# A change to a kernel

A Trainium2 kernel in raw Bass for eight cores. Each change is traced through the code before it is run; then its result is given, and at the end why.

## The inputs

From the reference program:

~~~python
kernel_name = 'mk_conv_seq_d4_conv_nhwc192_r2_8e08f4'
~~~

The reference program's inputs, by name, type and shape, before any split over the cores:

~~~text
x: float32 [16, 56, 56, 96]
L0_conv_norm1_gamma: float32 [96]
L0_conv_norm1_beta: float32 [96]
L0_conv_qkv_w: float32 [96, 288]
L0_conv_qkv_b: float32 [288]
L0_conv_proj_w: float32 [96, 96]
L0_conv_proj_b: float32 [96]
L0_conv_rel_bias_table: float32 [225, 6]
L0_conv_norm2_gamma: float32 [96]
L0_conv_norm2_beta: float32 [96]
L0_conv_mlp_w1: float32 [96, 384]
L0_conv_mlp_b1: float32 [384]
L0_conv_mlp_w2: float32 [384, 96]
L0_conv_mlp_b2: float32 [96]
L1_conv_W1: float32 [32, 96]
L1_conv_b1: float32 [32]
L1_conv_W2: float32 [32, 32]
L1_conv_b2: float32 [32]
L1_conv_mask_token: float32 [8, 32]
L1_conv_Wh: float32 [9216, 32]
L1_conv_bh: float32 [9216]
L1_conv_Wd: float32 [32, 96]
L1_conv_bd: float32 [32]
L1_conv_Wu: float32 [96, 32]
L1_conv_bu: float32 [96]
L2_conv_W1: float32 [32, 96]
L2_conv_b1: float32 [32]
L2_conv_W2: float32 [32, 32]
L2_conv_b2: float32 [32]
L2_conv_mask_token: float32 [8, 32]
L2_conv_Wh: float32 [9216, 32]
L2_conv_bh: float32 [9216]
L2_conv_Wd: float32 [32, 96]
L2_conv_bd: float32 [32]
L2_conv_Wu: float32 [96, 32]
L2_conv_bu: float32 [96]
L3_conv_norm1_g: float32 [96]
L3_conv_norm1_b: float32 [96]
L3_conv_qkv_w: float32 [96, 288]
L3_conv_qkv_b: float32 [288]
L3_conv_rpb_table: float32 [169, 6]
L3_conv_proj_w: float32 [96, 96]
L3_conv_proj_b: float32 [96]
L3_conv_norm2_g: float32 [96]
L3_conv_norm2_b: float32 [96]
L3_conv_fc1_w: float32 [96, 384]
L3_conv_fc1_b: float32 [384]
L3_conv_fc2_w: float32 [384, 96]
L3_conv_fc2_b: float32 [96]
~~~

## The kernel

This version passes the check below. Parts that the changes do not touch are left out, as marked.

~~~python
from contextlib import ExitStack
import math
import numpy as np
import concourse.bass as bass
import concourse.mybir as mybir
F32 = mybir.dt.float32
ALU = mybir.AluOpType
ACT = mybir.ActivationFunctionType
AX = mybir.AxisListType
CORES = 8
P = 128
C = 96
BATCH, SIDE = 16, 56
IMAGES = BATCH // CORES
HEADS = 6
HEAD_DIM = C // HEADS
HIDDEN = 4 * C
SLOTS = HEADS // 2
TILES = 4
SLOT = 64
LN_EPS = 1e-5
DMA = 16
HALO = 3
# ... lines 24 to 36 stand in the diff
    def tiles(self, j):
        return min(TILES, self.windows - TILES * j)
    def place(self, j, t):
        row, col = divmod(self.order[TILES * j + t], self.across)
        return row * self.window, col * self.window
    def runs(self, j):
        kinds = [self.kind_of_window(self.order[TILES * j + t]) for t in range(self.tiles(j))]
        cuts = [0] + [t for t in range(1, len(kinds)) if kinds[t] != kinds[t - 1]] + [len(kinds)]
        return [(kinds[a], a, b) for a, b in zip(cuts, cuts[1:])]
# ... lines 46 to 52 left out
class Constants:
    def __init__(self, nc, ctx):
        self.ident = ctx.enter_context(nc.sbuf_tensor("ident", [P, P], F32))
        self.ones = ctx.enter_context(nc.sbuf_tensor("ones", [P, 512], F32))
        self.minus_half = ctx.enter_context(nc.sbuf_tensor("minus_half", [P, 2, TILES], F32))
        self.cleared = nc.alloc_semaphore("ident_cleared")
    def make(self, pool):
        pool.memset(self.ident[:, :], 0.0).then_inc(self.cleared, 1)
# ... lines 61 to 65 left out
class SwinWeights:
    def __init__(self, nc, ctx, name, shape, w):
        self.shape, self.w = shape, w
        window, tokens = shape.window, shape.tokens
        def sb(label, dims):
            return ctx.enter_context(nc.sbuf_tensor(f"{name}_{label}", dims, F32))
        def sem(label):
            return nc.alloc_semaphore(f"{name}_{label}")
        self.head_mask = sb("head_mask", [C, 2])
        self.wqkv = sb("wqkv", [P, 3 * C])
        self.wproj = sb("wproj", [P, C])
        self.w1 = sb("w1", [P, HIDDEN])
        self.w2 = sb("w2", [P, HIDDEN // P, C])
        self.b2 = sb("b2", [2 * tokens, C])
        self.gamma = sb("gamma", [C, 2])
        self.beta_row = sb("beta_row", [C, 2, C + 1])
        self.bias_in = sb("bias_in", [C + 1, HIDDEN + 3 * C])
        self.table = sb("table", [window, HEADS, 2 * window - 1, window])
        self.rel_raw = sb("rel_raw", [SLOT, HEADS, SLOT])
        self.unreverse = sb("unreverse", [SLOT, 2, SLOT])
        self.mask = sb("mask", [P, 3, SLOT])
        self.rel = sb("rel", [P, 4, HEADS, SLOT])
        self.loaded, self.table_loaded, self.rel_loaded = sem("loaded"), sem("table_loaded"), sem("rel_loaded")
        self.zeroed, self.cleared, self.unreverse_done = sem("zeroed"), sem("cleared"), sem("unreverse_done")
        self.beta1_done, self.beta2_done, self.rel_ordered = sem("beta1_done"), sem("beta2_done"), sem("rel_ordered")
        self.folded = sem("folded")
        self.qkv_loaded = sem("qkv_loaded")
        self.qkv_parts = [
            (self.wqkv[0:C, :], w["qkv_w"]), (self.beta_row[:, 0, C:C + 1], w["beta1"]),
            (self.bias_in[C:C + 1, HIDDEN:], w["qkv_b"]), (self.gamma[:, 0:1], w["gamma1"]),
        ]
        self.parts = [
            (self.head_mask[:, :], w["head_mask"]), (self.w1[0:C, :], w["w1"]),
            (self.bias_in[C:C + 1, 0:HIDDEN], w["b1"]), (self.beta_row[:, 1, C:C + 1], w["beta2"]),
            (self.mask[:, :, :], w["mask"]), (self.gamma[:, 1:2], w["gamma2"]),
            (self.wproj[0:C, :], w["proj_w"]), (self.w2[:, :, :], w["w2"].rearrange("(j p) c -> p j c", p=P)),
            (self.wproj[C:C + 1, :], w["proj_b"]), (self.b2[:, :], w["b2"].to_broadcast([2 * tokens, C])),
        ]
    def load_table(self, eng):
        window, width = self.shape.window, 2 * self.shape.window - 1
        eng.dma_start(self.table[:, :, :, :].rearrange("x h r b -> x (h r) b"),
                      bass.AP(self.w["table"].tensor, 0, [[1, window], [width, HEADS * width], [1, window]])
                      ).then_inc(self.table_loaded, DMA)
    def load_qkv(self, eng, parts):
        eng.wait_ge(self.zeroed, 2)
        for dst, src in parts:
            eng.dma_start(dst, src).then_inc(self.qkv_loaded, DMA)
    def load(self, eng, parts):
        eng.wait_ge(self.zeroed, 2)
        for dst, src in parts:
            eng.dma_start(dst, src).then_inc(self.loaded, DMA)
    def load_rel(self, eng):
        window = self.shape.window
        eng.wait_ge(self.zeroed, 2)
        eng.wait_ge(self.table_loaded, DMA)
        for y in range(window):
            eng.dma_start(self.rel_raw[y * window:(y + 1) * window, :, 0:self.shape.tokens],
                          self.table[:, :, y:y + window, :].rearrange("x h a b -> x h (a b)")
                          ).then_inc(self.rel_loaded, DMA)
# ... lines 125 to 134 left out
    def fold_beta1(self, pe, bank1):
        pe.wait_ge(self.qkv_loaded, DMA * len(self.qkv_parts))
        pe.matmul(bank1[0:C + 1, 0:3 * C], self.beta_row[:, 0, :], self.wqkv[0:C, :], start=True, stop=True
                  ).then_inc(self.beta1_done, 1)
    def fold_beta2(self, pe, bank2):
        pe.wait_ge(self.loaded, DMA * len(self.parts))
        pe.matmul(bank2[0:C + 1, 0:HIDDEN], self.beta_row[:, 1, :], self.w1[0:C, :], start=True, stop=True
                  ).then_inc(self.beta2_done, 1)
    def order_rel(self, pe, bank):
        pe.wait_ge(self.unreverse_done, 1)
        pe.wait_ge(self.rel_loaded, DMA * self.shape.window)
# ... lines 146 to 148 left out
    def fold1(self, dve, bank1):
        dve.wait_ge(self.qkv_loaded, DMA * len(self.qkv_parts))
        dve.wait_ge(self.beta1_done, 1)
        dve.tensor_tensor(self.wqkv[C:C + 1, :], bank1[C:C + 1, 0:3 * C], self.bias_in[C:C + 1, HIDDEN:], ALU.add)
        dve.tensor_scalar(self.wqkv[0:C, :], self.wqkv[0:C, :], self.gamma[:, 0:1], None, ALU.mult
                          ).then_inc(self.folded, 1)
    def fold2(self, dve, bank2):
        dve.wait_ge(self.loaded, DMA * len(self.parts))
        dve.wait_ge(self.beta2_done, 1)
        dve.tensor_tensor(self.w1[C:C + 1, :], bank2[C:C + 1, 0:HIDDEN], self.bias_in[C:C + 1, 0:HIDDEN], ALU.add)
        dve.tensor_scalar(self.w1[0:C, :], self.w1[0:C, :], self.gamma[:, 1:2], None, ALU.mult
                          ).then_inc(self.folded, 1)
    def add_masks(self, dve, bank):
# ... lines 162 to 164 left out
        for kind in range(1, 4):
            last = dve.tensor_tensor(self.rel[:, kind, :, :], ordered,
                                     self.mask[:, kind - 1:kind, :].to_broadcast([P, HEADS, SLOT]), ALU.add)
        last.then_inc(self.folded, 1)
def fill_halo(pool, image, i, done):
    whole = image[0:C, i]
    pool.tensor_copy(whole[:, 0:SIDE, SIDE:WIDE], whole[:, 0:SIDE, 0:HALO]).then_inc(done, 1)
    pool.wait_ge(done, 2 * i + 1)
    pool.tensor_copy(whole[:, SIDE:WIDE, :], whole[:, 0:HALO, :]).then_inc(done, 1)
class Stage:
    def __init__(self, done, count):
        self.done, self.count = done, count
    def wait_for(self, eng):
        eng.wait_ge(self.done, self.count)
class SwinBuffers:
    def __init__(self, nc, ctx, name, shape, from_image):
        def sb(label, dims):
            return ctx.enter_context(nc.sbuf_tensor(f"{name}_{label}", dims, F32))
        N, TOKENS = shape.tokens, 2 * shape.tokens
        self.x_wide = sb("x_all", [P, shape.windows, C])
        self.x_all = self.x_wide[0:TOKENS]
        self.x_t = [sb(f"x_t{i}", [C, TILES, 2, N]) for i in range(2)] if from_image else None
        self.y = [sb(f"y{i}", [TOKENS, TILES, C]) for i in range(2)]
        self.stats = sb("stats", [TOKENS, 2, TILES, 6])
        self.moments = sb("moments", [TOKENS, 6, 2, TILES])
        self.rstd = sb("rstd", [TOKENS, 2, TILES])
        self.xn1, self.xn2 = (sb(f"xn{i}", [TOKENS, TILES, C]) for i in (1, 2))
        self.xn1_t = sb("xn1_t", [P, TILES, 2, SLOT])
        self.xn2_t, self.att_t = (sb(f"{s}_t", [P, TILES, 2, N]) for s in ("xn2", "att"))
        self.q_t = sb("q_t", [C, TILES, 2, SLOT])
        self.k_t = sb("k_t", [C, 2, TILES, 2, N])
        self.v_pair = [sb(f"v_pair{i}", [P, TILES, 2, SLOTS, 2 * HEAD_DIM + 2]) for i in range(2)]
        self.prob = [sb(f"prob{i}", [P, TILES, 2, SLOT]) for i in range(SLOTS)]
        self.row_max = sb("row_max", [P, SLOTS, TILES * 2])
        self.prob_t = [sb(f"prob_t{i}", [P, TILES, 2, SLOT]) for i in range(SLOTS)]
        self.inv_sum = sb("inv_sum", [P, TILES, HEADS])
        self.att = sb("att", [P, TILES, C])
        self.hid_t = sb("hid_t", [P, HIDDEN // P, TILES, 2, N])
        self.pads_done = nc.alloc_semaphore(f"{name}_pads_done")
# ... lines 204 to 218 left out
def swin_block(nc, block, banks, name, weights, buffers, consts, x_in, image, y_out, later, before):
    shape = weights.shape
    ident, minus_half, ones = consts.ident, consts.minus_half, consts.ones
    wqkv, wproj, w1, w2, b2 = weights.wqkv, weights.wproj, weights.w1, weights.w2, weights.b2
    rel, head_mask = weights.rel, weights.head_mask
    N, QUADS = shape.tokens, shape.quads
    WS = shape.window
    KEYS = 2 * SLOT
    TOKENS = 2 * N
    CHUNKS_OF_HIDDEN = HIDDEN // P
# ... lines 229 to 234 stand in the diff
        return nc.alloc_semaphore(f"{name}_{label}")
    x_all, x_t, y, xn1 = buffers.x_all, buffers.x_t, buffers.y, buffers.xn1
    stats, moments, rstd = buffers.stats, buffers.moments, buffers.rstd
# ... lines 238 to 268 left out
    LOADS = [(0, 1), (1, 5), (5, QUADS)]
# ... lines 270 to 274 left out
        sem(s) for s in ("stats_done", "sums_done", "mean_done", "var_done", "rstd_done"))
# ... lines 276 to 290 left out
    if to_image:
        y_taken, y_placed = sem("y_taken"), sem("y_placed")
    y_stored = [sem(f"y_stored{i}") for i in range(2)] if not to_image else None
    @block.sync
    def _(sp):
        def load_x(n):
            windows = slice(TILES * LOADS[n][0], min(TILES * LOADS[n][1], shape.windows))
            sp.dma_start(x_all[:, windows, :], x_in[:, windows, :]).then_inc(x_loaded[n], DMA)
# ... lines 299 to 307 left out
        if not to_image:
            for j in range(QUADS):
                n = shape.tiles(j)
                sp.wait_ge(y_done, j + 1)
                sp.dma_start(y_out[:, TILES * j:TILES * j + n, :], y[j % 2][:, 0:n, :]
                             ).then_inc(y_stored[j % 2], DMA)
            for i in range(2):
                sp.wait_ge(y_stored[i], DMA * len(range(i, QUADS, 2)))
    @block.tensor
    def _(pe):
        def transpose_quad(out, tiles, rows, n):
            for t in range(n):
                last = pe.transpose(out[0:C, t * rows:(t + 1) * rows], tiles[:, t, :], ident[0:rows, 0:rows])
            return last
        def halves(tokens, t):
            if FULL:
                return [(slice(SLOT * img, SLOT * (img + 1)), tokens[:, t, img, :]) for img in range(2)]
# ... lines 325 to 330 stand in the diff
                last = pe.transpose(x_ps[0:TOKENS, t, :], x_t[j % 2][:, t, :, :].rearrange("c i n -> c (i n)"),
                                    ident[0:C, 0:C])
            last.then_inc(x_taken, 1)
        def take_y(j):
            pe.wait_ge(y_done, j + 1)
            if j < FINAL:
                pe.wait_ge(gelu_done, 3 * (j + 1) + 2)
            else:
                pe.wait_ge(y_placed, j)
            transpose_quad(y_bank, y[j % 2], TOKENS, shape.tiles(j)).then_inc(y_taken, 1)
# ... lines 341 to 347 left out
        def key(j):
# ... lines 349 to 352 left out
            elif not from_image:
                pe.wait_ge(weights.folded, 1)
# ... lines 355 to 382 left out
        def attend(j, s):
# ... lines 384 to 388 left out
            elif s == 2 and j > 2 and to_image:
                pe.wait_ge(y_placed, j - 2)
# ... lines 391 to 404 left out
        def att_transposed(j):
            pe.wait_ge(att_done, j + 1)
            if j == MASKS_AT + 1:
                later.wait_for_masks(pe)
            if from_image:
                pe.wait_ge(x_copied, min(j + 4, QUADS))
# ... lines 411 to 422 left out
        def hidden(j, i):
            n = shape.tiles(j)
            if i == 0:
                pe.wait_ge(xn2_t_copied, j + 1)
                if j == 0 and not from_image:
                    pe.wait_ge(weights.folded, 3)
            elif i == 1:
                if j + 2 <= FINAL:
                    pe.wait_ge(s_added, SLOTS * (j + 2) + 1)
                elif j == FINAL and to_image:
                    pe.wait_ge(y_placed, j - 1)
# ... lines 434 to 451 left out
        def step(k):
            placed, earlier, prev, here, after, further, ahead = (
                0 <= k + n < QUADS for n in (-3, -2, -1, 0, 1, 2, 3))
            if k < 0 and (k > -3 or not from_image):
                keep_warm(2, banks[1])
            if k == -1:
                before.wait_for_all(pe)
            if placed and to_image and k <= QUADS:
                take_y(k - 3)
# ... lines 461 to 470 stand in the diff
                query(k + 1)
            if ahead and from_image:
                take_x(k + 3)
            if k == -3:
                before.finish_up(pe)
            if here:
                attend(k, 1)
                attend(k, 2)
                for s in range(SLOTS):
# ... lines 480 to 485 stand in the diff
                else:
                    weights.order_rel(pe, banks[4])
                    weights.fold_beta2(pe, banks[6])
# ... lines 489 to 498 left out
            if prev:
                hidden(k - 1, 2)
            if here:
# ... lines 502 to 511 stand in the diff
        if not from_image:
            pe.wait_ge(consts.cleared, 2)
            keep_warm(2, banks[1])
            weights.fold_beta1(pe, banks[0])
        swin_steps(shape, step)
    @block.scalar
    def _(act):
# ... lines 519 to 526 left out
        def key_copy(j):
# ... lines 528 to 531 left out
            if j == 0 and not from_image:
                act.wait_ge(weights.loaded, DMA * len(weights.parts))
# ... lines 534 to 561 left out
        def step(k):
            prev, here, after, further = (0 <= k + n < QUADS for n in (-1, 0, 1, 2))
            if after:
# ... lines 565 to 570 stand in the diff
            if prev:
                gelu(k - 1, 1)
            if further:
# ... lines 574 to 579 stand in the diff
                key_copy(k + 2)
            if after:
# ... lines 582 to 591 left out
    def _(pool):
# ... lines 593 to 624 left out
        def add_b2(j):
            pool.wait_ge(xn2_done, j + 1)
            if j == 0 and not from_image:
                pool.wait_ge(weights.loaded, DMA * len(weights.parts))
# ... lines 629 to 631 left out
        def step(k):
            earlier, prev, here, further, ahead = (0 <= k + n < QUADS for n in (-2, -1, 0, 2, 3))
            if earlier:
                add_b2(k - 2)
            if ahead and from_image:
                if k == -3:
                    pool.wait_ge(pads_done, 4)
                    before.wait_for_top(pool)
# ... lines 640 to 651 left out
            if k == 0 and from_image:
                before.wait_for_all(pool)
# ... lines 654 to 657 left out
        if not from_image:
            weights.clear(pool)
            consts.make(pool)
            pool.wait_ge(consts.cleared, 2)
        swin_steps(shape, step)
    @block.vector
    def _(dve):
# ... lines 665 to 710 left out
        def wait_for_x(j):
            if from_image:
                dve.wait_ge(x_copied, j + 1)
            elif j in [first for first, _ in LOADS]:
                dve.wait_ge(x_loaded[[first for first, _ in LOADS].index(j)], DMA)
# ... lines 716 to 726 left out
        def add_bias(j, s):
            dve.wait_ge(s_done, j + 1)
            for kind, a, b in shape.runs(j):
                bias = rel[:, kind, 2 * s:2 * s + 2, 0:N].unsqueeze(1).to_broadcast([P, b - a, 2, N])
# ... lines 731 to 751 left out
        def finish(j):
            n = shape.tiles(j)
            dve.wait_ge(mlp_done, j + 1)
            dve.wait_ge(b2_added, j + 1)
            if j > 1 and not to_image:
                dve.wait_ge(y_stored[j % 2], DMA * (j // 2))
            dve.tensor_tensor(y[j % 2][:, 0:n, :], mlp_ps[0:TOKENS, 0:n, :], tokens_of(j), ALU.add
                              ).then_inc(y_done, 1)
        def place_y(j):
            n = shape.tiles(j)
            dve.wait_ge(y_taken, j + 1)
            for t in range(n):
                row, col = shape.place(j, t)
                window = by_token(y_bank, n)[0:C, t].rearrange("c i (r x) -> c i r x", r=WS)
# ... lines 766 to 769 left out
            last.then_inc(y_placed, 1)
        def step(k):
            placed, earlier, prev, here, after, further, ahead = (
# ... lines 773 to 780 left out
            if k == -2:
                before.finish_adds(dve)
            if from_image and k + 2 in range(EARLY):
                normalise1(k + 2)
            if placed and to_image:
# ... lines 786 to 795 stand in the diff
                attention_out(k)
            if k == -1 and not from_image:
                weights.add_masks(dve, banks[4])
                dve.wait_ge(weights.folded, 2)
            if after:
                add_bias(k + 1, 0)
            if k == -1 and not from_image:
# ... lines 803 to 810 stand in the diff
            buffers.pad_ones(dve)
            norm_stats(-2)
            buffers.pad_zeros(dve)
            buffers.pad_sums(dve)
            weights.fold1(dve, banks[0])
# ... lines 816 to 819 left out
DOWN = 32
MASKS = 8
TAPS = 3
LAYERS = 2
# ... lines 824 to 826 left out
UNIT_ROWS = 7
UNIT = UNIT_ROWS * SIDE
GROUP = P // DOWN
HALVES = 2
# ... lines 831 to 835 left out
BANKS_OF_TURNS = -(-TURNS // TURNS_OF_BANK)
# ... lines 837 to 841 left out
class ConvWeights:
    def __init__(self, nc, ctx, w):
        def sb(label, dims):
            return ctx.enter_context(nc.sbuf_tensor(f"conv_{label}", dims, F32))
        self.w_front = sb("w_front", [C, LAYERS, 2, DOWN])
        self.b_front = sb("b_front", [P, LAYERS, 2])
# ... lines 848 to 851 left out
        self.w_hyper = sb("w_hyper", [OUTPUTS, LAYERS, OUTPUTS, FEATURES])
        self.w_up = sb("w_up", [P, LAYERS, C])
        self.b_up = sb("b_up", [C, LAYERS])
        self.down = [sb(f"down{i}", [OUTPUTS, PADDED, PADDED]) for i in range(IMAGES)]
        self.front = sb("front", [P, IMAGES, HALVES, UNIT_ROWS, PADDED])
# ... lines 857 to 861 left out
        self.unit_columns = sb("unit_columns", [P, GROUP])
        self.w_logits = sb("w_logits", [P, LAYERS, GROUP, MASKS])
        self.loaded, self.hyper_loaded = nc.alloc_semaphore("conv_loaded"), nc.alloc_semaphore("conv_hyper_loaded")
        self.repeated, self.blocks_done = nc.alloc_semaphore("conv_repeated"), nc.alloc_semaphore("conv_blocks_done")
        self.columns_copied = nc.alloc_semaphore("conv_columns_copied")
        self.parts, self.hyper_parts = [], []
# ... lines 868 to 883 left out
    def load(self, eng):
        for dst, src in self.parts:
            eng.dma_start(dst, src).then_inc(self.loaded, DMA)
        for dst, src in self.hyper_parts:
            eng.dma_start(dst, src).then_inc(self.hyper_loaded, DMA)
    def repeat(self, dve, ident):
# ... lines 890 to 896 left out
        dve.wait_ge(self.loaded, DMA * len(self.parts))
        dve.tensor_scalar(self.b2_sum[...], self.b2_sum[...], float(MASKS), None, ALU.mult)
    def blocks_on_pe(self, pe, bank, ident):
        pe.wait_ge(self.repeated, 1)
        pe.wait_ge(self.loaded, DMA * len(self.parts))
        same_mask = self.same_mask[...].rearrange("p b u m -> p (b u m)")
        same_unit = self.same_unit[...].rearrange("p q c m -> p (q c m)")
        unit_rows = self.unit_rows[...].rearrange("p c k -> p (c k)")
        pe.matmul(bank[:, 0:P], same_mask, same_mask, start=True, stop=True)
        pe.matmul(bank[:, P:2 * P], same_unit, unit_rows, start=True, stop=True)
        pe.matmul(bank[:, 2 * P:2 * P + GROUP], unit_rows, ident[0:GROUP, 0:GROUP], start=True, stop=True)
        for n in range(LAYERS):
            first = 2 * P + GROUP + n * MASKS
            last = pe.matmul(bank[:, first:first + MASKS], self.w2_rows[:, n].rearrange("j c k -> j (c k)"),
                             self.tokens[:, n, :], start=True, stop=True)
        last.then_inc(self.blocks_done, 1)
    def blocks_on_dve(self, dve, bank):
        dve.wait_ge(self.blocks_done, 1)
        dve.tensor_copy(self.unit_columns[:, :], bank[:, 2 * P:2 * P + GROUP]).then_inc(self.columns_copied, 1)
        dve.tensor_copy(self.mask_sums[:, :], bank[:, 0:P])
        dve.tensor_copy(self.unit_blocks[:, :], bank[:, P:2 * P])
        dve.wait_ge(self.columns_copied, 1)
        first = 2 * P + GROUP
        dve.tensor_tensor(
            self.w_logits[...],
# ... lines 922 to 930 stand in the diff
        self.conv.clear_borders(pool, image)
    def load(self, sp):
        self.conv.load(sp)
        self.last.load_table(sp)
        self.last.load_qkv(sp, self.last.qkv_parts)
        self.last.load(sp, self.last.parts)
        self.last.load_rel(sp)
    def repeat(self, dve):
        self.conv.repeat(dve, self.consts.ident)
    def order_rel(self, pe, bank):
        self.last.order_rel(pe, bank)
    def add_masks(self, dve, bank):
        dve.wait_ge(self.last.loaded, DMA * len(self.last.parts))
# ... lines 944 to 957 stand in the diff
    def finish_up(self, pe):
        self.up(pe, LAYERS - 1, *self.final)
    def finish_adds(self, dve):
        self.add_up(dve, LAYERS - 1, *self.final)
    def wait_for_top(self, pool):
        pool.wait_ge(self.up_added, ADDS * (LAYERS - 1) + IMAGES * GROUP)
    def wait_for_all(self, eng):
        eng.wait_ge(self.up_added, ADDS * LAYERS)
class Nothing:
    def clear(self, pool):
        pass
    def clear_borders(self, pool, image):
        pass
    def load(self, sp):
        pass
    def repeat(self, dve):
        pass
    def order_rel(self, pe, bank):
        pass
    def add_masks(self, dve, bank):
# ... lines 978 to 986 stand in the diff
    def finish_adds(self, dve):
        pass
    def wait_for_top(self, pool):
# ... lines 990 to 1005 stand in the diff
        used[0] += size
        return spare[:, used[0] - size:used[0]]
    wh_t = borrow(TURNS, OUTPUTS).rearrange("p (i o) -> p i o", o=OUTPUTS)
# ... lines 1009 to 1015 stand in the diff
    minus_top = sb("minus_top", [P, 1])
    row_sum = sb("row_sum", [P, 1])
# ... lines 1018 to 1031 stand in the diff
    exp_done = sem("exp_done")
    weight_spread, pooled_done, features_done, mwf_done = (
        sem(s) for s in ("weight_spread", "pooled_done", "features_done", "mwf_done"))
    wh_turned, wh_copied = sem("wh_turned"), sem("wh_copied")
    mwf_cleared, hyper_done = sem("mwf_cleared"), sem("hyper_done")
# ... lines 1037 to 1044 stand in the diff
        return [(b, g) for b in range(IMAGES) for g in range(HALVES)]
    def use_of(n, b, g):
        return IMAGES * HALVES * n + order(n).index((b, g))
    def up(pe, n, b, g):
        use = use_of(n, b, g)
        pe.wait_ge(mid_done, use + 1)
        for c in range(GROUP):
            if use > 0:
                pe.wait_ge(up_added, GROUP * (use - 1) + c + 1)
            pe.matmul(unit_ps[c][0:C, 0:UNIT], w_up[group(c), n, :], mid[group(c), b, g, :],
                      start=True, stop=True).then_inc(up_done, 1)
    def add_up(dve, n, b, g):
        use = use_of(n, b, g)
        for c in range(GROUP):
            dve.wait_ge(up_done, GROUP * use + c + 1)
            first = UNIT_ROWS * (GROUP * g + c)
            rows = image[0:C, b, first:first + UNIT_ROWS, 0:SIDE]
            dve.scalar_tensor_tensor(rows, unit_ps[c][0:C, 0:UNIT].rearrange("c (r x) -> c r x", r=UNIT_ROWS),
                                     b_up[:, n:n + 1], rows, ALU.add, ALU.add).then_inc(up_added, 1)
    def turns(j):
        return range(TURNS_OF_BANK * j, min(TURNS_OF_BANK * (j + 1), TURNS))
    def group(c):
        return slice(c * DOWN, (c + 1) * DOWN)
# ... lines 1068 to 1074 stand in the diff
                    start = (UNIT_ROWS * (c + GROUP * 0) + TAPS - 1 - g) * PADDED
                    sp.dma_start(flat[group(g), start:start + UNIT_ROWS * PADDED],
                                 front[group(c), b, 0, :, :].rearrange("p y x -> p (y x)")
                                 ).then_inc(down_loaded[b], DMA)
        for n in range(LAYERS):
            for b in range(IMAGES):
# ... lines 1081 to 1102 stand in the diff
                for h in range(HALVES):
                    last = pe.matmul(logit_ps[group(HALVES * b + h), 0:UNIT],
                                     weights.w_logits[:, n].rearrange("p c m -> p (c m)"), relu[:, b, h, :],
                                     start=True, stop=True)
            last.then_inc(softmax_pe, 1)
        def turn_max(n):
            pe.wait_ge(softmax_dve, steps_to(SOFTMAX_DVE, "row_max", n))
            pe.wait_ge(front_done, IMAGES * HALVES * (n + 1))
            pe.transpose(max_t_ps, row_max[:, :], ident[:, :]).then_inc(softmax_pe, 1)
# ... lines 1112 to 1115 left out
        def add_sums(n):
            pe.wait_ge(exp_done, n + 1)
            pe.matmul(sum_ps, weights.mask_sums[:, :], row_sum[:, :], start=True, stop=True).then_inc(softmax_pe, 1)
# ... lines 1119 to 1130 left out
        def turn_hyper(n, j):
            use = BANKS_OF_TURNS * n + j
            if use == 0:
                pe.wait_ge(weights.hyper_loaded, DMA * LAYERS)
            if j > 1:
                pe.wait_ge(wh_copied, use - 1)
# ... lines 1137 to 1158 left out
        def convolve(n, b, g):
            use = use_of(n, b, g)
            if b == g == 0:
                pe.wait_ge(w_conv_done, n + 1)
            if g == 0:
                pe.wait_ge(down_loaded[b], DMA * SHIFTS * (n + 1))
                pe.wait_ge(lower_loaded[b], DMA * SHIFTS * (n + 1))
            if use > 1:
                pe.wait_ge(mid_done, use - 1)
            for k in range(TAPS):
                for c in range(GROUP):
                    first = UNIT_ROWS * (GROUP * g + c) + 1
# ... lines 1171 to 1174 left out
        def layer(n):
# ... lines 1176 to 1179 left out
            add_sums(n)
            turn_hyper(n, 2)
            spread_weight(n)
# ... lines 1183 to 1188 stand in the diff
            convolve(n, *first)
            convolve(n, *second)
            up(pe, n, *first)
            convolve(n, *third)
            up(pe, n, *second)
# ... lines 1194 to 1228 stand in the diff
                           accum_out=row_sum[:, :]).then_inc(exp_done, 1)
        def copy_hyper(n, j):
            act.wait_ge(wh_turned, BANKS_OF_TURNS * n + j + 1)
# ... lines 1232 to 1240 left out
                           ).then_inc(hyper_copied[1], 1)
        def convolved(n, b, g):
            use = use_of(n, b, g)
# ... lines 1244 to 1252 stand in the diff
            copy_filters(n)
            for b, g in order(n):
                convolved(n, b, g)
# ... lines 1256 to 1262 stand in the diff
                    start = (UNIT_ROWS * (c + GROUP * 1) + TAPS - 1 - g) * PADDED
                    pool.dma_start(flat[group(g), start:start + UNIT_ROWS * PADDED],
                                 front[group(c), b, 1, :, :].rearrange("p y x -> p (y x)")
                                 ).then_inc(lower_loaded[b], DMA)
        for n in range(LAYERS):
# ... lines 1268 to 1273 left out
    def _(dve):
        def statistics(n):
            dve.wait_ge(softmax_pe, steps_to(SOFTMAX_PE, "logits", n))
            dve.tensor_reduce(row_max[:, :], logit_ps[:, 0:UNIT], AX.X, ALU.max).then_inc(softmax_dve, 1)
# ... lines 1278 to 1298 left out
        def weights_of(n):
# ... lines 1300 to 1311 left out
            for i in range(HALVES):
                outputs = slice(i * JS * GROUP * GROUP, (i + 1) * JS * GROUP * GROUP)
                turned = unit_ps[HALVES + i][0:OUTPUTS, 0:JS * P].rearrange("p (a s) -> p a s", s=DOWN)
                bias = w_hyper[:, n, outputs, DOWN].rearrange("p (a c) -> p a c", c=GROUP)
                for b in range(IMAGES):
                    last = dve.tensor_tensor(w_conv[:, b, outputs].rearrange("p (a c) -> p a c", c=GROUP),
                                             turned[:, :, b * GROUP:(b + 1) * GROUP], bias, ALU.add)
            last.then_inc(w_conv_done, 1)
        dve.memset(mwf[:, :], 0.0).then_inc(mwf_cleared, 1)
        for n in range(LAYERS):
# ... lines 1322 to 1333 stand in the diff
        consts = Constants(nc, ctx)
        first = SwinWeights(nc, ctx, "first", SWINS[0], swin_weights[0])
# ... lines 1336 to 1348 stand in the diff
    x = np.roll(x, (-shape.shift, -shape.shift), axis=(1, 2))
    x = x.reshape(IMAGES, across, n, across, n, C).transpose(0, 2, 4, 1, 3, 5)
    return x.reshape(IMAGES * shape.tokens, shape.windows, C)[:, shape.order]
def from_windows(y, shape):
    n, across = shape.window, shape.across
    y = y[:, np.argsort(shape.order)].reshape(IMAGES, n, n, across, across, C).transpose(0, 3, 1, 4, 2, 5)
    return np.roll(y.reshape(IMAGES, SIDE, SIDE, C), (shape.shift, shape.shift), axis=(1, 2))
def swin_constants(shape):
    n, across, tokens = shape.window, shape.across, shape.tokens
    region = np.zeros((SIDE, SIDE), np.float32)
    parts = (slice(0, -n), slice(-n, -shape.shift), slice(-shape.shift, None))
# ... lines 1360 to 1364 left out
    for kind, window in enumerate((across - 1, (across - 1) * across, shape.windows - 1)):
# ... lines 1366 to 1370 left out
def swin_arrays(shape, gamma1, beta1, qkv_w, qkv_b, proj_w, proj_b, table, gamma2, beta2, w1, b1, w2, b2):
    heads = [*range(0, HEADS, 2), *range(1, HEADS, 2)]
    order = [*range(2 * C)] + [2 * C + h * HEAD_DIM + d for h in heads for d in range(HEAD_DIM)]
# ... lines 1374 to 1402 left out
    for layer, shape in SWINS.items():
# ... lines 1404 to 1412 left out
    last = SWINS[3]
# ... lines 1414 to 1419 left out
~~~

## The check

Each version is built for the chip and then run in the instruction-level simulator with its race detector on. The run must end, and the outputs must be finite and agree with the reference within bounds. A version can fail by a data race, a semaphore race, a deadlock, NaN or inf, wrong values, a read of memory that it has not written, or a refusal by the build. The simulator fills memory that was never written with NaN and refuses most reads of bytes that still belong to an earlier tile.

## Change 1, to the kernel above

~~~diff
--- before.py
+++ after.py
@@ -24,13 +24,16 @@
 WIDE = SIDE + HALO
 WARM = 256
 class SwinShape:
-    def __init__(self, window, shift):
+    def __init__(self, window, shift, inner_first=None):
         self.window, self.shift = window, shift
         self.tokens = window * window
         self.across = SIDE // window
         self.windows = self.across ** 2
         self.quads = -(-self.windows // TILES)
-        self.order = sorted(range(self.windows), key=self.kind_of_window)
+        by_kind = sorted(range(self.windows), key=self.kind_of_window)
+        inner = [w for w in by_kind if self.kind_of_window(w) == 0]
+        edge = [w for w in by_kind if self.kind_of_window(w) > 0]
+        self.order = inner[:inner_first] + edge + inner[len(inner[:inner_first]):]
     def kind_of_window(self, window):
         row, col = divmod(window, self.across)
         return int(col == self.across - 1) + 2 * int(row == self.across - 1)
@@ -229,6 +232,7 @@
     FINAL = QUADS - 1
     MASKS_AT = 8
     EARLY = 2
+    UPPER_PLACED = 9
     FULL = N == SLOT
     from_image, to_image = x_in is None, y_out is None
     def sem(label):
@@ -325,6 +329,8 @@
             return [(slice(0, TOKENS), tokens[:, t, :, :].rearrange("p i n -> p (i n)"))]
         def take_x(j):
             pe.wait_ge(x_cut, j + 1)
+            if j == 0:
+                pe.wait_ge(weights.folded, 3)
             if 0 < j < 4:
                 pe.wait_ge(x_copied, j)
             for t in range(shape.tiles(j)):
@@ -461,10 +467,17 @@
             if after:
                 key(k + 1)
                 value(k + 1)
+            if k == QUADS + 1 and to_image:
+                take_y(k - 3)
+                later.front_on_pe(pe, banks[4], 0)
             if earlier:
                 mlp_out(k - 2)
-            if placed and to_image and k > QUADS:
+            if k == QUADS + 1 and to_image:
+                later.relu_on_pe(pe, banks[6], 1)
+            if k == QUADS + 2 and to_image:
                 take_y(k - 3)
+                later.front_on_pe(pe, banks[1], 1)
+                later.blocks_on_pe(pe, banks[0])
             if here:
                 attend(k, 0)
             if after:
@@ -480,6 +493,9 @@
                     weigh(k, s)
             if prev:
                 xn2_transposed(k - 1)
+            if k == QUADS and to_image:
+                pe.wait_ge(y_placed, UPPER_PLACED)
+                later.relu_on_pe(pe, banks[6], 0)
             if k == -1:
                 if from_image:
                     pe.matmul(o_bank[:, :], ones[:, 0:P], ones[:, :], start=True, stop=True)
@@ -502,10 +518,6 @@
                 project(k)
             if k == MASKS_AT:
                 later.order_rel(pe, banks[6])
-            if k == QUADS:
-                later.fold_on_pe(pe, [banks[2], banks[3], banks[4]])
-            if k > QUADS and to_image:
-                keep_warm(2, banks[1])
         def keep_warm(n, free):
             for _ in range(n):
                 pe.matmul(free[:, 0:WARM], ones[:, 0:P], ones[:, 0:WARM], start=True, stop=True)
@@ -565,6 +577,9 @@
                 query_copy(k + 1)
             if prev:
                 xn2_t_copy(k - 1)
+            if k == QUADS:
+                later.relu_on_act(act, banks[6], 0)
+            if prev:
                 gelu(k - 1, 0)
             if here:
                 att_t_copy(k)
@@ -574,6 +589,10 @@
                 xn1_t_copy(k + 2)
             if prev:
                 gelu(k - 1, 2)
+            if k == QUADS:
+                later.front_on_act(act, banks[4], 0)
+                later.relu_on_act(act, banks[6], 1)
+                later.front_on_act(act, banks[1], 1)
             if after:
                 exp(k + 1, 0)
             if further:
@@ -786,10 +805,12 @@
                 place_y(k - 3)
             if after:
                 v_copy(k + 1)
-            if earlier:
+            if earlier and k < QUADS:
                 finish(k - 2)
             if prev:
                 normalise2(k - 1)
+            if earlier and k >= QUADS:
+                finish(k - 2)
             if ahead and from_image:
                 copy_x(k + 3)
             if here:
@@ -803,8 +824,8 @@
                 weights.fold2(dve, banks[6])
             if k == MASKS_AT:
                 later.add_masks(dve, banks[6])
-            if k == QUADS:
-                later.fold_on_dve(dve, [banks[2], banks[3], banks[4]])
+            if k == QUADS + 2:
+                later.blocks_on_dve(dve, banks[0])
             if k == QUADS - 2:
                 later.repeat(dve)
         if not from_image:
@@ -922,9 +943,50 @@
             bank[:, first:first + LAYERS * MASKS].rearrange("p (n m) -> p n m", n=LAYERS).unsqueeze(2)
             .to_broadcast([P, LAYERS, GROUP, MASKS]),
             self.unit_columns[:, :].unsqueeze(1).unsqueeze(3).to_broadcast([P, LAYERS, GROUP, MASKS]), ALU.mult)
+class Features:
+    def __init__(self, nc, ctx, image, weights):
+        def sem(label):
+            return nc.alloc_semaphore(f"conv_{label}")
+        self.image, self.weights = image, weights
+        self.relu = ctx.enter_context(nc.sbuf_tensor("conv_relu", [P, IMAGES, HALVES, UNIT], F32))
+        self.relu_in, self.relu_done = sem("relu_in"), sem("relu_done")
+        self.front_in, self.front_done = sem("front_in"), sem("front_done")
+    def order(self, n):
+        if n == 0:
+            return [(b, h) for h in range(HALVES) for b in range(IMAGES)]
+        return [(b, h) for b in range(IMAGES) for h in range(HALVES)]
+    def use_of(self, n, b, h):
+        return IMAGES * HALVES * n + self.order(n).index((b, h))
+    def half_on_pe(self, pe, bank, n, b, h, kind):
+        for c in range(GROUP):
+            first = UNIT_ROWS * (GROUP * h + c)
+            last = pe.matmul(bank[c * DOWN:(c + 1) * DOWN, 0:UNIT], self.weights.w_front[:, n, kind, :],
+                             self.image[0:C, b, first:first + UNIT_ROWS, 0:SIDE], start=True, stop=True)
+        return last
+    def relu_on_pe(self, pe, bank, n, b, h):
+        use = self.use_of(n, b, h)
+        if use == 0:
+            pe.wait_ge(self.weights.loaded, DMA * len(self.weights.parts))
+        else:
+            pe.wait_ge(self.relu_done, use)
+        self.half_on_pe(pe, bank, n, b, h, 1).then_inc(self.relu_in, 1)
+    def front_on_pe(self, pe, bank, n, b, h):
+        use = self.use_of(n, b, h)
+        if use > 0:
+            pe.wait_ge(self.front_done, use)
+        self.half_on_pe(pe, bank, n, b, h, 0).then_inc(self.front_in, 1)
+    def relu_on_act(self, act, bank, n, b, h):
+        act.wait_ge(self.relu_in, self.use_of(n, b, h) + 1)
+        act.activation(self.relu[:, b, h, :], bank[:, 0:UNIT], ACT.Relu, bias=self.weights.b_front[:, n, 1:2]
+                       ).then_inc(self.relu_done, 1)
+    def front_on_act(self, act, bank, n, b, h):
+        act.wait_ge(self.front_in, self.use_of(n, b, h) + 1)
+        act.activation(self.weights.front[:, b, h, :, 1:1 + SIDE],
+                       bank[:, 0:UNIT].rearrange("p (y x) -> p y x", y=UNIT_ROWS),
+                       ACT.Gelu_apprx_sigmoid, bias=self.weights.b_front[:, n, 0:1]).then_inc(self.front_done, 1)
 class Later:
-    def __init__(self, conv, last, consts):
-        self.conv, self.last, self.consts = conv, last, consts
+    def __init__(self, conv, last, consts, features):
+        self.conv, self.last, self.consts, self.features = conv, last, consts, features
     def clear(self, pool):
         self.last.clear(pool)
     def clear_borders(self, pool, image):
@@ -944,14 +1006,18 @@
         self.last.add_masks(dve, bank)
     def wait_for_masks(self, pe):
         pe.wait_ge(self.last.folded, 1)
-    def fold_on_pe(self, pe, banks):
-        self.last.fold_beta2(pe, banks[0])
-        self.last.fold_beta1(pe, banks[1])
-        self.conv.blocks_on_pe(pe, banks[2], self.consts.ident)
-    def fold_on_dve(self, dve, banks):
-        self.last.fold2(dve, banks[0])
-        self.last.fold1(dve, banks[1])
-        self.conv.blocks_on_dve(dve, banks[2])
+    def blocks_on_pe(self, pe, bank):
+        self.conv.blocks_on_pe(pe, bank, self.consts.ident)
+    def blocks_on_dve(self, dve, bank):
+        self.conv.blocks_on_dve(dve, bank)
+    def relu_on_pe(self, pe, bank, b):
+        self.features.relu_on_pe(pe, bank, 0, b, 0)
+    def front_on_pe(self, pe, bank, b):
+        self.features.front_on_pe(pe, bank, 0, b, 0)
+    def relu_on_act(self, act, bank, b):
+        self.features.relu_on_act(act, bank, 0, b, 0)
+    def front_on_act(self, act, bank, b):
+        self.features.front_on_act(act, bank, 0, b, 0)
 class ConvTail:
     def __init__(self, up, add_up, up_added, final):
         self.up, self.add_up, self.up_added, self.final = up, add_up, up_added, final
@@ -978,9 +1044,17 @@
         pass
     def wait_for_masks(self, pe):
         pass
-    def fold_on_pe(self, pe, banks):
-        pass
-    def fold_on_dve(self, dve, banks):
+    def blocks_on_pe(self, pe, bank):
+        pass
+    def blocks_on_dve(self, dve, bank):
+        pass
+    def relu_on_pe(self, pe, bank, b):
+        pass
+    def front_on_pe(self, pe, bank, b):
+        pass
+    def relu_on_act(self, act, bank, b):
+        pass
+    def front_on_act(self, act, bank, b):
         pass
     def finish_up(self, pe):
         pass
@@ -990,16 +1064,16 @@
         pass
     def wait_for_all(self, eng):
         pass
-def dyn_conv_pair(nc, block, banks, ctx, image, consts, weights, before, last_buffers):
+def dyn_conv_pair(nc, block, banks, ctx, image, consts, weights, features, last, before, last_buffers):
     ident, ones = consts.ident, consts.ones
-    w_front, b_front, w_hyper, w_up, b_up = (
-        weights.w_front, weights.b_front, weights.w_hyper, weights.w_up, weights.b_up)
+    w_hyper, w_up, b_up = weights.w_hyper, weights.w_up, weights.b_up
     down, front = weights.down, weights.front
     def sb(label, dims):
         return ctx.enter_context(nc.sbuf_tensor(f"conv_{label}", dims, F32))
     def sem(label):
         return nc.alloc_semaphore(f"conv_{label}")
     spare = last_buffers.x_wide[:, :, :].rearrange("p w c -> p (w c)")
+    mid = spare[:, spare.shape[1] - IMAGES * HALVES * UNIT:].rearrange("p (b h u) -> p b h u", b=IMAGES, h=HALVES)
     used = [0]
     def borrow(*dims):
         size = math.prod(dims)
@@ -1009,7 +1083,7 @@
     hyper_t = borrow(HALVES, JS, OUTPUTS).rearrange("p (i j o) -> p i j o", i=HALVES, j=JS)
     weight, share = borrow(UNIT), borrow(P)
     w_conv = borrow(IMAGES, OUTPUTS)[0:OUTPUTS].rearrange("p (b o) -> p b o", b=IMAGES)
-    relu = borrow(IMAGES, HALVES, UNIT).rearrange("p (b h u) -> p b h u", b=IMAGES, h=HALVES)
+    relu, relu_done, front_done = features.relu, features.relu_done, features.front_done
     row_max = sb("row_max", [P, 1])
     top = sb("top", [1, IMAGES, MASKS])
     top_wide = sb("top_wide", [1, IMAGES, UNITS, MASKS])
@@ -1018,14 +1092,11 @@
     inv_sum = sb("inv_sum", [P, 1])
     pooled = sb("pooled", [P, HALVES, IMAGES])
     mwf = sb("mwf", [P, DOWN])
-    mid = sb("mid", [P, IMAGES, HALVES, UNIT])
     conv_ps, unit_ps = banks[0:HALVES], banks[HALVES:HALVES + GROUP]
     relu_ps, front_ps = banks[6], banks[7]
     logit_ps, turned_ps = relu_ps, conv_ps
     max_t_ps = front_ps[0:1, 256:256 + P]
     top_ps, sum_ps, mwf_ps = front_ps[:, 200:201], front_ps[:, 201:202], front_ps[:, 202:202 + IMAGES]
-    relu_in, relu_done = sem("relu_in"), sem("relu_done")
-    front_in, front_done = sem("front_in"), sem("front_done")
     down_loaded = [sem(f"down_loaded{i}") for i in range(IMAGES)]
     lower_loaded = [sem(f"lower_loaded{i}") for i in range(IMAGES)]
     softmax_pe, softmax_dve = sem("softmax_pe"), sem("softmax_dve")
@@ -1037,8 +1108,6 @@
     hyper_copied = [sem(f"hyper_copied{i}") for i in range(HALVES)]
     hyper_turned, w_conv_done = sem("hyper_turned"), sem("w_conv_done")
     conv_done, mid_done, up_done, up_added = sem("conv_done"), sem("mid_done"), sem("up_done"), sem("up_added")
-    def half_of(n, b, h):
-        return (n * IMAGES + b) * HALVES + h
     def order(n):
         if n == LAYERS - 1:
             return [(b, g) for g in range(HALVES) for b in range(IMAGES)]
@@ -1068,7 +1137,7 @@
     @block.sync
     def _(sp):
         def shift_rows(n, b):
-            sp.wait_ge(front_done, half_of(n, b, HALVES - 1) + 1)
+            sp.wait_ge(front_done, features.use_of(n, b, 0) + 1)
             flat = down[b][:, :, :].rearrange("p y x -> p (y x)")
             for g in range(TAPS):
                 for c in range(GROUP):
@@ -1081,22 +1150,11 @@
                 shift_rows(n, b)
     @block.tensor
     def _(pe):
-        def front_half(out, n, b, h, kind):
-            for c in range(GROUP):
-                first = UNIT_ROWS * (GROUP * h + c)
-                last = pe.matmul(out[group(c), 0:UNIT], w_front[:, n, kind, :],
-                                 image[0:C, b, first:first + UNIT_ROWS, 0:SIDE], start=True, stop=True)
-            return last
-        def features(n, b, h):
-            use = half_of(n, b, h)
+        def both(n, b, h):
             if n > 0:
                 pe.wait_ge(up_added, ADDS * (n - 1) + UNITS * b + GROUP * (h + 1))
-            if use > 0:
-                pe.wait_ge(relu_done, use)
-            front_half(relu_ps, n, b, h, 1).then_inc(relu_in, 1)
-            if use > 0:
-                pe.wait_ge(front_done, use)
-            front_half(front_ps, n, b, h, 0).then_inc(front_in, 1)
+            features.relu_on_pe(pe, relu_ps, n, b, h)
+            features.front_on_pe(pe, front_ps, n, b, h)
         def logits(n):
             pe.wait_ge(relu_done, IMAGES * HALVES * (n + 1))
             for b in range(IMAGES):
@@ -1183,6 +1241,10 @@
             turn_hyper(n, 3)
             turn_hyper(n, 4)
             pool_features(n)
+            if n == 0:
+                last.fold_beta2(pe, relu_ps)
+            else:
+                last.fold_beta1(pe, relu_ps)
             hyper(n)
             turn_filters(n)
             first, second, third, fourth = order(n)
@@ -1194,35 +1256,30 @@
             convolve(n, *fourth)
             up(pe, n, *third)
             if n + 1 < LAYERS:
-                features(n + 1, 0, 0)
-                features(n + 1, 0, 1)
+                pe.wait_ge(last.folded, 2)
+                both(n + 1, 0, 0)
+                both(n + 1, 0, 1)
                 up(pe, n, *fourth)
-                features(n + 1, 1, 0)
-                features(n + 1, 1, 1)
+                both(n + 1, 1, 0)
+                both(n + 1, 1, 1)
                 logits(n + 1)
         before.wait_for(pe)
         for b in range(IMAGES):
-            for h in range(HALVES):
-                features(0, b, h)
+            features.relu_on_pe(pe, relu_ps, 0, b, 1)
+            features.front_on_pe(pe, front_ps, 0, b, 1)
         logits(0)
         for n in range(LAYERS):
             layer(n)
     @block.scalar
     def _(act):
-        def features(n, b, h):
-            use = half_of(n, b, h)
-            act.wait_ge(relu_in, use + 1)
+        def both(n, b, h):
             if n > 0:
                 act.wait_ge(pooled_done, n)
-            act.activation(relu[:, b, h, :], relu_ps[:, 0:UNIT], ACT.Relu, bias=b_front[:, n, 1:2]
-                           ).then_inc(relu_done, 1)
-            act.wait_ge(front_in, use + 1)
+            features.relu_on_act(act, relu_ps, n, b, h)
             if n > 0:
                 act.wait_ge(down_loaded[b], DMA * SHIFTS * n)
                 act.wait_ge(lower_loaded[b], DMA * SHIFTS * n)
-            act.activation(front[:, b, h, :, 1:1 + SIDE],
-                           front_ps[:, 0:UNIT].rearrange("p (y x) -> p y x", y=UNIT_ROWS),
-                           ACT.Gelu_apprx_sigmoid, bias=b_front[:, n, 0:1]).then_inc(front_done, 1)
+            features.front_on_act(act, front_ps, n, b, h)
         def exp(n):
             act.wait_ge(softmax_dve, steps_to(SOFTMAX_DVE, "minus_top", n))
             act.activation(weight[:, :], logit_ps[:, 0:UNIT], ACT.Exp, bias=minus_top[:, :],
@@ -1244,9 +1301,8 @@
             act.wait_ge(conv_done, use + 1)
             act.activation(mid[:, b, g, :], conv_ps[use % 2][:, 0:UNIT], ACT.Gelu_apprx_sigmoid).then_inc(mid_done, 1)
         for n in range(LAYERS):
-            for b in range(IMAGES):
-                for h in range(HALVES):
-                    features(n, b, h)
+            for b, h in features.order(n)[IMAGES if n == 0 else 0:]:
+                both(n, b, h)
             exp(n)
             for j in range(BANKS_OF_TURNS):
                 copy_hyper(n, j)
@@ -1256,7 +1312,7 @@
     @block.gpsimd
     def _(pool):
         def shift_rows(n, b):
-            pool.wait_ge(front_done, half_of(n, b, HALVES - 1) + 1)
+            pool.wait_ge(front_done, features.use_of(n, b, 1) + 1)
             flat = down[b][:, :, :].rearrange("p y x -> p (y x)")
             for g in range(TAPS):
                 for c in range(GROUP):
@@ -1322,12 +1378,16 @@
             statistics(n)
             pool_pixels(n)
             weights_of(n)
+            if n == 0:
+                last.fold2(dve, relu_ps)
+            else:
+                last.fold1(dve, relu_ps)
             for b, g in order(n)[:-1]:
                 add_up(dve, n, b, g)
             if n + 1 < LAYERS:
                 add_up(dve, n, *order(n)[-1])
     return ConvTail(up, add_up, up_added, order(LAYERS - 1)[-1])
-SWINS = {0: SwinShape(8, 4), 3: SwinShape(7, 3)}
+SWINS = {0: SwinShape(8, 4, 20), 3: SwinShape(7, 3)}
 def network(nc, x, y, swin_weights, conv_weights):
     with ExitStack() as ctx:
         image = ctx.enter_context(nc.sbuf_tensor("image", [P, IMAGES, WIDE, WIDE], F32))
@@ -1336,13 +1396,14 @@
         conv = ConvWeights(nc, ctx, conv_weights)
         last = SwinWeights(nc, ctx, "last", SWINS[3], swin_weights[3])
         banks = [ctx.enter_context(nc.psum_tensor(f"bank{i}", [P, 512], F32)) for i in range(8)]
+        features = Features(nc, ctx, image, conv)
         block = ctx.enter_context(nc.Block())
         with ExitStack() as first_ctx:
             first_buffers = SwinBuffers(nc, first_ctx, "first", first.shape, False)
             first_done = swin_block(nc, block, banks, "first", first, first_buffers, consts, x, image, None,
-                                    Later(conv, last, consts), Nothing())
+                                    Later(conv, last, consts, features), Nothing())
         last_buffers = SwinBuffers(nc, ctx, "last", last.shape, True)
-        tail = dyn_conv_pair(nc, block, banks, ctx, image, consts, conv, first_done, last_buffers)
+        tail = dyn_conv_pair(nc, block, banks, ctx, image, consts, conv, features, last, first_done, last_buffers)
         swin_block(nc, block, banks, "last", last, last_buffers, consts, None, image, y, Nothing(), tail)
 def to_windows(x, shape):
     n, across = shape.window, shape.across
~~~

### Trace

1. The diff, in order.
- `SwinShape`: new `inner_first`, new `order`.
- PE in the first block: `take_x(0)` waits `folded` 3. Fronts go to `banks[4]` and `banks[1]`, relus to `banks[6]`, blocks to `banks[0]`. The fold at `k == QUADS` and the late `keep_warm` are removed.
- ACT: relu before `gelu(k-1,0)`, three activations after `gelu(k-1,2)`.
- DVE: `finish` after `normalise2` for k >= 13, `blocks_on_dve` moved from k == 13 to k == 15.
- New `Features` with `conv_relu`, and forwarders in `Later` and `Nothing`.
- `dyn_conv_pair`: `mid` into `spare`, `relu` out of it; the last block's folds go into the layers through `relu_ps`; `front_done` counts come from `use_of`.
- `SWINS[0]` gets 20.

2. Window order. The first shape has 49 windows, so QUADS = 13: 36 inner, 13 edge. The order is inner 0..19, then 13 edge, then inner 20..35. `UPPER_PLACED = 9` covers positions 0..35, i.e. inner 0..22 and all edges. If window row r lands at image rows 8r+4..8r+11 modulo 56 (the roll by 4), rows 0..27 need window rows 0, 1, 2 and 6: inner 0..17 plus edges. Quads 9..12 hold inner 23..35, rows 28 and up. With `inner_first=None`, `inner[:None]` is everything and the tail is empty, so the last shape keeps its order. `runs` cuts at any change of kind, so a return to kind 0 is handled.

3. Space. `conv_relu` is 2*2*392*4 = 6272 B per partition and now also exists during the first block. The first buffers come to about 63.7 KB by the printed shapes, the last ones to about 69.3 KB. In the later phase the old `mid` (6272 B) is exchanged for `conv_relu`, so that total is unchanged, and the first phase stays below it.

4. `mid` in `spare`. The last `x_wide` has 64*96 = 6144 floats; `mid` takes 4576..6143. Borrowed: `wh_t`, 2304 if TURNS = 24 and OUTPUTS = 96 (the constants are left out), then 576 + 392 + 128 + 192, total 3592. No overlap. `copy_x(j)` reaches float 4576 only at quad 11, while `finish_up` reads `mid` at k = -3. That closes on these counts.

5. Can the end of the first block deadlock? At k = 13 PE waits `y_placed` 9, given by `place_y(8)` at k = 11. `take_y(11)` at k = 14 waits `y_done` 12, from `finish(11)` at DVE k = 13, which needs `mlp_out(11)`, issued earlier on PE. ACT waits for `front_in` 1 only after `gelu(12,2)`, whose matmuls are in PE's k = 13. `mlp_out(12)` needs gelus already queued ahead. `take_y(12)` waits `y_placed` 12, from `place_y(11)` at k = 14. No cycle appears.

6. Banks. Does relu in `banks[6]` overwrite an unread tile at k = 13? Bank names are left out. `att_transposed` carries both the mask wait and the `x_copied` wait, which fits bank 6 holding `x_ps` and the attention transpose; project(12) was issued a step earlier. Unseen lines decide the rest. Bank 0 at k = 15 follows `take_y(12)`, which waits for `finish(12)`.

7. Counts for `front_done`. Layer 0 order is (0,0),(1,0),(0,1),(1,1): SP waits 1 and 2, Pool 3 and 4. Layer 1: SP 5 and 7, Pool 6 and 8. PE issues (0,1),(1,1) after the block, and ACT's `features.order(0)[2:]` matches.

8. Moved folds. `fold_beta2` writes bank 6 after `add_sums(0)` waited `exp_done`, so both readers of the logits are past. `fold2` raises `folded` to 2 and PE waits for 2 before `both(1,0,0)`. `fold1` gives 3, awaited by `take_x(0)`. DVE queues `fold1` ahead of the adds PE needs, so it cannot block.

9. Moved blocks: what orders the DVE writes of `w_logits` before PE reads them? The write is the last `tensor_tensor` of `blocks_on_dve`, which has no `then_inc`. The only increment in the function is `columns_copied`, on its first copy, and only DVE waits for it in the printed lines. Before the change it ran at k = 13, followed on DVE by `place_y(11)` and `place_y(12)`, whose `last.then_inc(y_placed, 1)` came later in the same strict FIFO queue. Now at k = 15 the step runs `place_y(12)` first, giving the thirteenth `y_placed`, and `blocks_on_dve` comes near the end, after the last increment.

10. The reader: PE runs `before.wait_for(pe)`, then relu and front for (0,1) and (1,1), then `logits(0)`. The `Stage` construction is left out; in the printed DVE step the last completion of the first block is `y_placed` 13. `logits(0)` waits only `relu_done` 4. That comes from ACT, fed by `relu_in` from PE; neither depends on DVE's blocks. `blocks_done` runs from PE to DVE, the wrong direction. `mwf_cleared` and `softmax_dve` come after the blocks on DVE, but `logits` waits for neither. So `weights.w_logits[:, n]` is read with no edge from its writer. The Trainium skill on the architecture states that engines run in parallel and synchronise only through semaphores; likely lateness of the reader is not an order.

11. `mask_sums` is read in `add_sums`, after `exp_done`, which depends on DVE's `minus_top`, issued after the blocks; that one is ordered.

12. Weighing. Order, space, counts and the moved folds hold on the printed lines. The missing edge on `conv` `w_logits` (DVE write, PE read) exists in every schedule and is met at `logits(0)`. A race detector should report it before any value is compared. The residual doubt is the unseen `Stage` return. The forecast is a data race.

Verdict before the run: it fails with a data race (chance of passing: 10 in 100).

### Result

The version failed with a data race.

~~~text
RaceCondition: Single-core race (core 0)
READ(conv_w_logits) without proper synchronization with prior op WRITE(conv_w_logits) which is DVE instruction #571, but this READ is only synchronized with DVE instructions through #567.
Prior Instruction I-3557 : DVE TensorTensor wait:S[conv_columns_copied]>=1 out=[dt.float32@conv_w_logits_set:[[64, 128], [1, 64]]] in=[dt.float32@bank0_set+260:[[512, 128], [8, 2], [0, 4], [1, 8]], dt.float32@conv_unit_columns_set:[[4, 128], [0, 2], [1, 4], [0, 8]]] op=AluOpType.mult 
Current Instruction I-3636 :  PE Matmult wait:S[conv_relu_done]>=4 out=[dt.float32@bank6_set:[[512, 32], [1, 392]]] in=[dt.float32@conv_relu_set:[[1568, 128], [1, 392]], dt.float32@conv_w_logits_set:[[64, 128], [1, 32]]] start_tensor_calc=True stop_tensor_calc=True tile_size=(128, 32) tile_position=(0, 0) 
~~~

## Trying a fix

Steps 9 and 10 found it. DVE instruction #571 is the `w_logits` multiply, fourth of the DVE instructions of `blocks_on_dve`; PE is ordered only through #567, before them. I-3636 waits `conv_relu_done` 4, which does not depend on the multiply.

~~~diff
--- before.py
+++ after.py
@@ -943,5 +943,6 @@
             bank[:, first:first + LAYERS * MASKS].rearrange("p (n m) -> p n m", n=LAYERS).unsqueeze(2)
             .to_broadcast([P, LAYERS, GROUP, MASKS]),
-            self.unit_columns[:, :].unsqueeze(1).unsqueeze(3).to_broadcast([P, LAYERS, GROUP, MASKS]), ALU.mult)
+            self.unit_columns[:, :].unsqueeze(1).unsqueeze(3).to_broadcast([P, LAYERS, GROUP, MASKS]), ALU.mult
+            ).then_inc(self.columns_copied, 1)
 class Features:
     def __init__(self, nc, ctx, image, weights):
@@ -1268,4 +1269,5 @@
             features.relu_on_pe(pe, relu_ps, 0, b, 1)
             features.front_on_pe(pe, front_ps, 0, b, 1)
+        pe.wait_ge(weights.columns_copied, 2)
         logits(0)
         for n in range(LAYERS):
~~~

The multiply raises `columns_copied` to 2 and PE waits for 2 before `logits(0)`, so the write, and the DVE reads of `banks[0]`, precede it. DVE's own wait for 1 comes before the second increment, so it stays sound. No cycle: the blocks need only PE work already issued. No space or semaphore is added. The doubt is a second hidden fault in left-out lines, such as the early use of `front`, banks 4 and 6, or the moved folds. Chance of passing: 77 in 100.

The patched version passed the check.

The check found no second fault behind the first; the patched version was not run on a chip. The patch cures the fault with an edge from the multiply to `logits(0)`. What it gives up is that those matmuls, and the PE instructions queued behind them, cannot start before the multiply ends; the halves of (0,1) and (1,1) still go ahead of the wait. The two hunks were run only together.

## Why change 1 failed

The rule is in the code and in the Trainium skill's architecture page: engines run in parallel, and a semaphore has to order a write on one before a read on another. In the passing kernel the `w_logits` write had no increment of its own; what protected it was the `y_placed` increment of a later `place_y` on the same DVE queue. A chip has no other edge here, so PE could load stale `w_logits`.

The trace in hindsight. Steps 9 and 10 decided it.

Step 1 is false where it lists `take_x(0)` under the first block: `take_x` is called only under `from_image`, so that wait is in the last block, as step 8 uses it.

Step 3 is false in its totals. "The first buffers come to about 63.7 KB": the printed shapes give 64,352 B. "the last ones to about 69.3 KB": they give 69,888 B. The conclusion on space stands.

Step 4's 2304 and 3592 rest on constants left out, step 6 on unseen bank names, and step 10 on the unseen `Stage`. The message settles the last for this pair: nothing that PE waits for covers the write. The patched version shows no fault from the `mid` placement or the banks in the simulator.

To carry over. When a block of writes moves later on one engine's queue, find which later increment on that queue its readers on other engines relied on. Check that this increment, or another that the readers wait for, still follows the last write and is waited for before the first read.
